# A change to a kernel

A Trainium2 kernel in raw Bass. Each change is traced through the code before it is run; then its result is given, and at the end why.

## The inputs

From the reference program:

~~~python
kernel_name = 'mk_decoder_postln_d2_seqx_r8_53abc7'
~~~

The reference program's inputs, by name, type and shape:

~~~text
x: float32 [32, 64, 256]
ctx_2048: float32 [32, 64, 256]
L0_attn_Wq: float32 [256, 256]
L0_attn_Wk: float32 [256, 256]
L0_attn_Wv: float32 [256, 256]
L0_attn_Wo: float32 [256, 256]
L0_attn_gamma: float32 [16]
L0_attn_beta: float32 [16]
L0_xattn_q_w: float32 [256, 256]
L0_xattn_q_b: float32 [256]
L0_xattn_k_w: float32 [256, 256]
L0_xattn_k_b: float32 [256]
L0_xattn_v_w: float32 [256, 256]
L0_xattn_v_b: float32 [256]
L0_xattn_k_img_w: float32 [256, 256]
L0_xattn_k_img_b: float32 [256]
L0_xattn_v_img_w: float32 [256, 256]
L0_xattn_v_img_b: float32 [256]
L0_xattn_o_w: float32 [256, 256]
L0_xattn_o_b: float32 [256]
L0_xattn_norm_q_w: float32 [256]
L0_xattn_norm_k_w: float32 [256]
L0_xattn_norm_k_img_w: float32 [256]
L0_ffn_Wg: float32 [16, 256]
L0_ffn_W1: float32 [16, 176, 256]
L0_ffn_W3: float32 [16, 176, 256]
L0_ffn_W2: float32 [16, 256, 176]
L0_ffn_Ws1: float32 [352, 256]
L0_ffn_Ws3: float32 [352, 256]
L0_ffn_Ws2: float32 [256, 352]
L1_attn_Wq: float32 [256, 256]
L1_attn_Wk: float32 [256, 64]
L1_attn_Wv: float32 [256, 64]
L1_attn_Wo: float32 [256, 256]
L1_xattn_Wq: float32 [256, 256]
L1_xattn_Wk: float32 [256, 256]
L1_xattn_Wv: float32 [256, 256]
L1_ffn_rw1: float32 [256, 128]
L1_ffn_rw2: float32 [128, 8]
L1_ffn_w1: float32 [8, 256, 1024]
L1_ffn_b1: float32 [8, 1024]
L1_ffn_w2: float32 [8, 1024, 256]
L1_ffn_b2: float32 [8, 256]
~~~

## The kernel

This version passes the check below. Parts that the changes do not touch are left out, as marked.

~~~python
import concourse.bass as bass
from concourse import mybir
from contextlib import ExitStack
import numpy as np
F32 = mybir.dt.float32
U32 = mybir.dt.uint32
ACT = mybir.ActivationFunctionType
ALU = mybir.AluOpType
AX = mybir.AxisListType.X
BATCH, SEQ, DIM = 32, 64, 256
TOKENS = BATCH * SEQ
P = 128
TILES = TOKENS // P
# ... lines 14 to 16 left out
KC = DIM // P
# ... lines 18 to 22 left out
E1, I1, TOP1 = 8, 1024, 2
# ... lines 24 to 27 left out
class Event:
# ... lines 29 to 35 left out
    def prime(self, engine):
        engine.sem_inc(self.sem, self.per * self.step)
# ... lines 38 to 41 left out
        self.sem, self.per, self.k = es.enter_context(nc.semaphore(name)), per, 0
# ... lines 43 to 49 left out
    def __init__(self, sem, k=0):
        self.sem, self.k = sem, k
# ... lines 52 to 57 left out
class Ring:
# ... lines 59 to 78 left out
    def skip(self, engine, count, g, first, end):
        a, b = self.at[first] if first else 0, self.at[end] if end else len(self.uses)
        before, n = (sum(count is self.full or self.emptied[e] is count for _, e in part)
                     for part in (self.uses[:a], self.uses[a:b]))
# ... lines 83 to 86 left out
        engine.sem_inc(count.sem, n)
# ... lines 88 to 99 left out
def settle(engine, passed):
    engine.sem_inc(passed, 1)
# ... lines 102 to 104 left out
    last = max(lag for _, lag in stages)
# ... lines 106 to 135 left out
def core_pe(nc, pe, g, c, ring, still, masked, S, OB, weights, turned, values, O, OT, ident, out_product,
            fill=None):
    hc = c.h // KC
    for step in range(TG + c.lag + 2):
        if step < TG:
            t = step
            for b in range(c.nb):
# ... lines 143 to 151 left out
                m, lo = divmod(8 * b, hc)
# ... lines 153 to 229 left out
def mask_bank(nc, act, dst, src, hm, c, b, which):
    m, lo = divmod(8 * b, c.h // KC)
# ... lines 232 to 246 left out
    def __init__(self, es, nc, fx, x, continues=None):
        self.fx = fx
# ... lines 249 to 281 left out
def softmax_act(nc, act, g, c, ring, S, W, WT, OT, scale, empty=None):
    for step in range(TG + c.lag + 1):
        if step < TG:
            for b in range(2):
                act.wait_ge(c.s_used.sem, c.s_used.at(g, 2 * step + b))
                part = W[:, step % 2, 8 * b:8 * b + 8, :]
                nc.scalar.activation(part, part, ACT.Exp, scale=scale).then_inc(c.p_ready.sem, 1)
# ... lines 289 to 305 left out
        last = nc.tensor.transpose(ring.bank(name)[:, m * P:(m + 1) * P], src, ident[:])
# ... lines 307 to 310 left out
        last = nc.tensor.matmul(dst, stills[i], movings[i], start=i == 0, stop=i == n - 1)
# ... lines 312 to 314 left out
def layer0(nc, es, io, fx):
    PJ, SB, OB = fx.PJ, fx.SB, fx.OB
# ... lines 317 to 319 left out
    fx.linear_core, fx.softmax_core = la, xa
# ... lines 321 to 329 left out
    ahead = [((n, t), e) for n, e in (("la_qk", "D"), ("xa_k", "D"), ("la_v", "A")) for t in range(TG)]
# ... lines 331 to 353 left out
    fx.norms = (ln1, ln2)
# ... lines 355 to 357 left out
    with ExitStack() as mem:
        def sb(name, shape):
            return mem.enter_context(nc.sbuf_tensor("l0_" + name, shape, F32))
# ... lines 361 to 374 left out
        W, WT = sb("W", [P, 2, H16, SEQ]), sb("WT", [P, 2, H16 // 2, P])
# ... lines 376 to 389 left out
        with nc.Block() as block:
            @block.sync
            def _(sp):
# ... lines 393 to 418 left out
                for dst, done, n in ((fx.xs[SHARED * TOKENS:, :], fx.slots_zeroed, fx.NS0),
                                     (fx.xs1[TOKENS:, :], fx.slots_zeroed1, fx.NS1)):
                    sp.dma_start(dst.rearrange("(n p) d -> p n d", p=P),
                                 fx.zeros[:].unsqueeze(1).broadcast_to([P, n, DIM])).then_inc(done, 16)
            @block.gpsimd
            def _(pool):
# ... lines 425 to 427 left out
                for a in range(2):
                    half = slice(a * SEQ, (a + 1) * SEQ)
# ... lines 430 to 456 left out
            def _(act):
# ... lines 458 to 460 left out
                def inputs(g):
# ... lines 462 to 467 left out
                    for t in range(TG):
                        name = ("la_v", t)
                        ring.wait_full(act, g - 1, name)
                        for s in range(PER):
                            half = slice(s * SEQ, (s + 1) * SEQ)
# ... lines 473 to 479 left out
                def group(g):
# ... lines 481 to 484 left out
                    for step in range(TG + la.lag + 2):
                        if step < TG:
                            for b in range(la.nb):
                                act.wait_ge(la.s_used.sem, la.s_used.at(g, step * la.nb + b))
                                part = W[:, step % 2, 8 * b:8 * b + 8, :]
                                nc.scalar.activation(part, part, ACT.Square, scale=0.25).then_inc(la.p_ready.sem, 1)
# ... lines 491 to 532 left out
            def _(dve):
# ... lines 534 to 547 left out
                def inputs(g, chain, at):
                    for t in range(TG):
                        name = ("la_qk", t)
                        ring.wait_full(dve, g - 1, name)
                        nc.vector.tensor_tensor(QB[:, t, :].rearrange("p (n o) -> p n o", o=P),
                                                ring.bank(name)[:].rearrange("p (n o) -> p n o", o=P),
                                                cb[:].unsqueeze(1).broadcast_to([P, 4, P]),
                                                ALU.add).then_inc(emptied["D"].sem, 1)
# ... lines 556 to 559 left out
                    for t in range(TG):
                        name = ("xa_k", t)
                        ring.wait_full(dve, g - 1, name)
                        nc.vector.tensor_tensor(QB2[:, t, DIM:2 * DIM], ring.bank(name)[:, 0:DIM], kb[:],
                                                ALU.add).then_inc(emptied["D"].sem, 1)
# ... lines 565 to 573 left out
                def group(g):
                    def residual(name, t, old, norm):
                        ring.wait_full(dve, g, (name, t))
                        nc.vector.tensor_tensor(X[:, t, :], ring.bank((name, t))[:, 0:DIM], old,
                                                ALU.add).then_inc(emptied["D"].sem, 1)
# ... lines 579 to 582 left out
                    for step in range(TG + la.lag + 3):
# ... lines 584 to 590 left out
                        for name, t in la.fillers.get(step, []):
                            bank = ring.bank((name, t))
                            if name == "xa_v":
                                ring.wait_full(dve, g, (name, t))
                                for a in range(2):
                                    half = slice(a * SEQ, (a + 1) * SEQ)
# ... lines 597 to 617 left out
                    for n, t in xq_steps:
                        if n == "xa_q":
                            ring.wait_full(dve, g, (n, t))
                            nc.vector.tensor_tensor(QB2[:, t, 0:DIM], ring.bank((n, t))[:, 0:DIM], qb[:],
                                                    ALU.add).then_inc(emptied["D"].sem, 1)
# ... lines 623 to 772 left out
class Route:
    def __init__(self, es, nc, mem, kept, x, e, k, groups, slot_tiles, first_tile,
# ... lines 775 to 777 left out
        sb = lambda n, shape, dt=F32: mem.enter_context(nc.sbuf_tensor(x + n, shape, dt))
# ... lines 779 to 795 left out
        self.texp = sb("texp", [P, first_tile + slot_tiles], I32)
        sem = lambda n: es.enter_context(nc.semaphore(x + n))
        self.shifted, self.exped = sem("shifted"), sem("exped")
        self.counted = sem("counted")
        self.placed = sem("placed")
# ... lines 801 to 818 left out
    def on_dve(self, nc, dve, logits, tri, last_first, thresholds, tile_row, rank_bank, total_bank):
# ... lines 820 to 897 left out
        v.tensor_copy(self.texp[:, self.first_tile:], self.texpf[:]).then_inc(self.placed, 1)
# ... lines 899 to 910 left out
def follows(ahead, k):
    return ahead is None or ahead >= k
def moe0(nc, es, io, fx):
# ... lines 914 to 916 left out
    with ExitStack() as mem:
        def sb(name, shape, dt=F32):
            return mem.enter_context(nc.sbuf_tensor("m0_" + name, shape, dt))
        def sem(name):
            return es.enter_context(nc.semaphore("m0_" + name))
# ... lines 922 to 924 left out
        XG, XGT = sb("XG", [P, 4, DIM]), sb("XGT", [P, 2, KC * P])
        SG, H, HT = sb("SG", [P, 2, I0]), sb("H", [P, 2, I0]), sb("HT", [P, 2, 2, P])
# ... lines 927 to 929 left out
        BT, BH, BU, BY = fx.PJ, fx.SB[0:2], fx.SB[2:4], fx.OB
# ... lines 931 to 934 left out
        u_full, gate, h_done = sem("u_full"), sem("gate"), sem("h_done")
        ht_full, ht_used = sem("ht_full"), sem("ht_used")
        y_full, y_used = sem("y_full"), sem("y_used")
        stored = [sem(f"stored{b}") for b in range(2)]
        with nc.Block() as block:
            @block.sync
            def _(sp):
                for b in range(2):
                    sp.sem_inc(stored[b], 16)
                def load(j, b):
                    sp.wait_ge(t_full, j + 1)
                    sp.dma_start(XG[:, b, :], fx.xs[bass.ds(j * P, P), :]).then_inc(ld_x[b], 16)
# ... lines 947 to 950 left out
                sp.dma_start(W2A[:, E0:EALL, :], io["w2"][0:P, E0:EALL, :]).then_inc(ld_sh, 16)
                sp.dma_start(W2B[0:KI, E0:EALL, :], io["w2"][P:I0, E0:EALL, :]).then_inc(ld_sh, 16)
# ... lines 953 to 955 left out
                sp.dma_start(W2A[:, 0:E0, :], io["w2"][0:P, 0:E0, :]).then_inc(ld_w, 16)
                sp.dma_start(W2B[0:KI, 0:E0, :], io["w2"][P:I0, 0:E0, :]).then_inc(ld_w, 16)
                for j in range(4, 7):
                    load(j, j % 4)
                def step(j, b, ahead):
# ... lines 961 to 963 left out
                    sp.dma_start(fx.ys[bass.ds(j * P, P), :], Y[:, b % 2, :]).then_inc(stored[b % 2], 16)
# ... lines 965 to 968 left out
            def _(pool):
                pool.wait_ge(ld_xd, 16)
                pool.wait_ge(fx.slots_zeroed, 16)
                pool.wait_ge(r.placed, 1)
# ... lines 973 to 978 left out
            def _(act):
                r.on_act(nc, act)
                def rows(j, b):
                    act.wait_ge(t_full, j + 5)
                    nc.scalar.activation(XGT[:, b % 2, :], BT[b % 2][:, 0:KC * P], ACT.Copy).then_inc(t_used, 1)
                def silu(j, b):
                    act.wait_ge(u_full, j + 1)
                    nc.scalar.activation(SG[:, b % 2, :], BU[b % 2][:, 0:I0], ACT.Silu).then_inc(gate, 1)
                def turned_product(j, b):
                    act.wait_ge(ht_full, j + 1)
                    nc.scalar.activation(HT[:, b % 2, 0, :], BH[b % 2][:, 0:P], ACT.Copy)
                    nc.scalar.activation(HT[0:KI, b % 2, 1, :], BH[b % 2][0:KI, P:2 * P], ACT.Copy).then_inc(ht_used, 1)
# ... lines 991 to 1005 left out
            def _(dve):
# ... lines 1007 to 1010 left out
                def product(j, b):
                    dve.wait_ge(gate, j + 1)
                    nc.vector.tensor_tensor(H[:, b % 2, :], BU[b % 2][:, I0:IW], SG[:, b % 2, :],
                                            ALU.mult).then_inc(h_done, 1)
# ... lines 1015 to 1024 left out
            def _(pe):
                pe.sem_inc(t_full, 4)
                r.on_pe(nc, pe, fx.before, fx.ones, BH[0], BH[1])
                def expert(j):
                    return pe.value_load(r.texp[0:1, bass.ds(j, 1)], min_val=0, max_val=EALL - 1)
# ... lines 1030 to 1035 left out
                def gate_up(j, b):
# ... lines 1037 to 1041 left out
                    last.then_inc(u_full, 1)
                def turn_product(j, b):
                    pe.wait_ge(h_done, j + 1)
                    nc.tensor.transpose(BH[b % 2][:, 0:P], H[:, b % 2, 0:P], fx.ident[:])
                    nc.tensor.transpose(BH[b % 2][0:KI, P:2 * P], H[:, b % 2, P:I0], fx.ident[:]).then_inc(ht_full, 1)
                def step(j, b, ahead):
                    if follows(ahead, 3):
                        rows(j + 3, (b + 3) % 4)
                    if follows(ahead, 2):
                        gate_up(j + 2, b + 2)
                    if follows(ahead, 1):
                        turn_product(j + 1, b + 1)
                    e = expert(j)
                    if not follows(ahead, 2):
                        pe.wait_ge(y_used, j - 1)
                    pe.wait_ge(ht_used, j + 1)
                    nc.tensor.matmul(BY[b % 2][:, 0:DIM], HT[:, b % 2, 0, :], W2A[:, bass.ds(e, 1), :],
                                     start=True, stop=False)
                    nc.tensor.matmul(BY[b % 2][:, 0:DIM], HT[0:KI, b % 2, 1, :], W2B[0:KI, bass.ds(e, 1), :],
                                     start=False, stop=True).then_inc(y_full, 1)
                def routed():
                    pe.wait_ge(r.placed, 1)
# ... lines 1064 to 1073 left out
def layer1(nc, es, io, fx):
    PJ, SB, OB = fx.PJ, fx.SB, fx.OB
# ... lines 1076 to 1107 left out
    with ExitStack() as mem:
        def sb(name, shape, dt=F32):
            return mem.enter_context(nc.sbuf_tensor("l1_" + name, shape, dt))
        wq, wk, wv, wo = sb("wq", [P, KC, DIM]), sb("wk", [P, KC, DIM]), sb("wv", [P, KC, SEQ]), sb("wo", [P, KC, DIM])
        xwq, xwkv = sb("xwq", [P, KC, DIM]), sb("xwkv", [P, KC, 2 * DIM])
        rw1, rw2 = sb("rw1", [P, KC, P]), sb("rw2", [P, E1])
# ... lines 1114 to 1122 left out
        W, WT = sb("W", [P, 2, H32, SEQ]), sb("WT", [P, 2, H16 // 2, P])
# ... lines 1124 to 1132 left out
        with nc.Block() as block:
            @block.sync
            def _(sp):
# ... lines 1136 to 1139 left out
                with sp.Fori(0, GROUPS) as g:
                    ring.wait_filled_before(sp, g, ("xb_v", TG - 1))
                    sp.dma_start(CT[:], io["cT"][:, bass.ds(g * GTOK, GTOK)].rearrange(
                        "(m p) t -> p m t", p=P)).then_inc(ld_c.sem, 16)
                    sp.wait_ge(combined.sem, combined.at(g, -1))
                    for dst, src, first in ((XIN[:], fx.xs, 0), (SH[:, 0], fx.ys, 0), (SH[:, 1], fx.ys, TOKENS)):
                        sp.dma_start(dst, src[bass.ds(g * GTOK + first, GTOK), :].rearrange(
                            "(t p) d -> p t d", p=P)).then_inc(ld_r.sem, 16)
            @block.gpsimd
            def _(pool):
                def gather(g):
                    pool.wait_ge(combined.sem, combined.at(g, -1))
                    nc.gpsimd.tensor_copy(slots[:], fx.pos0[:, bass.ds(g * TG, TG), :]).then_inc(slots_read.sem, 1)
                    pool.wait_ge(slots_read.sem, slots_read.at(g, 0))
                    settle(pool, fx.pool_passed)
                    for t in range(TG):
                        for k in range(TOP0):
                            pool.indirect_dma_start(
                                out=GA[:, t, k, :], out_offset=None, in_=fx.ys,
                                in_offset=bass.IndirectOffsetOnAxis(ap=slots[:, t, k:k + 1], axis=0),
# ... lines 1160 to 1167 left out
                for a in range(2):
                    half = slice(a * SEQ, (a + 1) * SEQ)
                    nc.gpsimd.memset(VS[half, :, :, :, a * 17 + 16:a * 17 + 17].rearrange(
                        "p t s j o -> p (t s) j o"), 1.0)
                    last = nc.gpsimd.memset(VX[half, :, :, a * 9 + 8:a * 9 + 9], 1.0)
# ... lines 1173 to 1189 left out
            def _(act):
# ... lines 1191 to 1193 left out
                with act.Fori(0, GROUPS) as g:
# ... lines 1195 to 1199 left out
                    def empty(name, t):
# ... lines 1201 to 1203 left out
                        for s in range(PER):
                            half = slice(s * SEQ, (s + 1) * SEQ)
                            last = nc.scalar.activation(VX[half, t, :, s * 9:s * 9 + 8],
                                                        heads(ring.bank((name, t))[half, 0:DIM], H32), ACT.Copy)
# ... lines 1208 to 1216 left out
                    for t in range(TG):
                        name = ("sa_v", t)
                        ring.wait_full(act, g, name)
                        for a in range(2):
                            half = slice(a * SEQ, (a + 1) * SEQ)
                            last = nc.scalar.activation(
                                VS[half, t, :, :, a * 17:a * 17 + 16].rearrange("p s (v i) d -> p (s v) i d", i=2),
                                ring.bank(name)[half, 0:PER * SEQ].rearrange("p (v d) -> p v d", d=16).unsqueeze(
                                    2).broadcast_to([SEQ, PER * 4, 2, 16]), ACT.Copy)
# ... lines 1226 to 1252 left out
                    act.dma_start(fx.xs1[bass.ds(g * GTOK, GTOK), :].rearrange(
                        "(t p) d -> p t d", p=P), X[:]).then_inc(kept_x.sem, 16)
                    ring.wait_full(act, g, ("r1_h", 0))
                    nc.scalar.activation(HR[:], ring.bank(("r1_h", 0))[:], ACT.Gelu).then_inc(emptied["A"].sem, 1)
                act.wait_ge(kept_x.sem, 16 * (GROUPS + 1))
            @block.vector
            def _(dve):
                emptied["D"].prime(dve)
                combined.prime(dve)
                def combine(g, chain, at):
                    chain.link(dve, at, nc.vector.tensor_scalar(weight[:], fx.wt0[:, bass.ds(g * TG, TG), :],
                                                                1.0, None, ALU.mult))
                    dve.wait_ge(ld_r.sem, ld_r.at(g, 0))
                    chain.link(dve, at, nc.vector.tensor_tensor(XN[:], XIN[:], SH[:, 0], ALU.add))
                    chain.link(dve, at, nc.vector.tensor_tensor(XN[:], XN[:], SH[:, 1], ALU.add))
                    dve.wait_ge(gathered.sem, gathered.at(g, TG - 1))
                    for k in range(TOP0):
                        for t in range(TG):
                            last = nc.vector.scalar_tensor_tensor(out=XN[:, t, :], in0=GA[:, t, k, :],
                                                                  scalar=weight[:, t, k:k + 1], in1=XN[:, t, :],
                                                                  op0=ALU.mult, op1=ALU.add)
# ... lines 1274 to 1279 left out
                def group(g, more):
                    def residual(name, t, norm, order):
# ... lines 1282 to 1285 left out
                        nc.vector.tensor_tensor(x, y, x, ALU.add).then_inc(emptied["D"].sem, 1)
                        ring.wait_emptied(dve, g, (name, t))
                        norm.moments(nc, dve, g, t, X[:, t, :], st, mv, dve_chain)
                    def head_sums(n, name, squares):
                        for t in range(TG):
                            ring.wait_emptied(dve, g, (name, t))
                            last = nc.vector.tensor_reduce(SS[:, n, t, :], heads(squares[:, t, :], H32), AX, ALU.add)
# ... lines 1293 to 1314 left out
                    for n, values, done in ((0, QN, qn), (1, KN, kn)):
                        for t in range(TG):
                            nc.vector.tensor_tensor(heads(values[:, t, :], H32), heads(values[:, t, :], H32),
                                                    R[:, n, t, :].unsqueeze(2).broadcast_to([P, H32, D32]),
# ... lines 1319 to 1332 left out
                    nc.vector.tensor_scalar(fx.LG1[:, bass.ds(g * TG, TG), :],
                                            ring.bank(name)[:, 0:TG * E1].rearrange("p (t e) -> p t e", e=E1),
# ... lines 1335 to 1342 left out
            def _(pe):
                full.prime(pe)
                pe.wait_ge(ld_n, NLOADS + 16)
                with pe.Fori(0, GROUPS) as g:
# ... lines 1347 to 1349 left out
                    def turn_rows(name, t, done, src):
                        ring.before_fill(pe, g, (name, t))
                        pe.wait_ge(done.sem, done.at(g, t))
                        turn(nc, pe, g, ring, (name, t), [src[:, t, m * P:(m + 1) * P] for m in range(KC)], fx.ident)
# ... lines 1354 to 1369 left out
                    def context(name, t):
                        if (name, t) == ("xb_k", 0):
                            pe.wait_ge(ld_c.sem, ld_c.at(g, 0))
                        lo = DIM if name == "xb_v" else 0
                        fill(name, t, chunks(CT, t), [xwkv[:, m, lo:lo + DIM] for m in range(KC)], DIM)
                    def out_sa(bank, t):
                        return product(nc, bank[:, 0:DIM], chunks(OT, t), [wo[:, m, :] for m in range(KC)])
                    core_pe(nc, pe, g, sa, ring, QKT[:, 0:KC], KM, SB, OB, WS, WT, VS, O, OT, fx.ident, out_sa,
# ... lines 1378 to 1388 left out
                    def out_xb(bank, t):
                        for a in range(2):
                            last = nc.tensor.transpose(bank[:, a * P:(a + 1) * P], OT[:, a, t * P:(t + 1) * P],
                                                       fx.ident[:])
                        return last
                    core_pe(nc, pe, g, xb, ring, KT, QM, SB, OB, W, None, VX, O, OT, fx.ident, out_xb)
# ... lines 1395 to 1397 left out
                    fill("r1_h", 0, [rw1[:, m, :] for m in range(KC)], [XT[:, m, :] for m in range(KC)], GTOK)
                    name = ("r1_logit", 0)
                    ring.before_fill(pe, g, name)
                    ring.wait_emptied(pe, g, ("r1_h", 0))
                    for t in range(TG):
                        last = nc.tensor.matmul(ring.bank(name)[:, t * E1:(t + 1) * E1], HR[:, t * P:(t + 1) * P],
                                                rw2[:], start=True, stop=True)
                    last.then_inc(full.sem, 1)
def moe1(nc, es, io, fx):
    NS, CH = fx.NS1, I1 // P
    E2 = 2 * E1
    HALF, HC = I1 // 2, CH // 2
    with ExitStack() as kept:
        def keep(name, shape):
            return kept.enter_context(nc.sbuf_tensor("m1_" + name, shape, F32))
        def sem(name):
            return es.enter_context(nc.semaphore("m1_" + name))
        AC, ZB = keep("AC", [P, TILES, E2]), keep("ZB", [P, DIM])
        z_done = sem("z_done")
        with ExitStack() as mem:
            def sb(name, shape):
# ... lines 1419 to 1429 stand in the diff
                at[0] += n
# ... lines 1431 to 1437 stand in the diff
            BT, BU, BH, BY = fx.PJ, fx.SB[0:2], fx.SB[2:4], fx.OB
            ld_s, ld_xd = sem("ld_s"), sem("ld_xd")
            ld_w1 = [sem(f"ld_w1_{i}") for i in range(E1 // 2)]
            ld_w2 = [sem(f"ld_w2_{e}") for e in range(E1)]
            w1_in = sem("w1_in")
            sent = sem("sent")
            ld_x = [sem(f"ld_x{b}") for b in range(4)]
# ... lines 1445 to 1452 stand in the diff
                @block.sync
                def _(sp):
                    for b in range(2):
                        sp.sem_inc(stored[b], 16)
                    for dst, src in ((b1T, io["b1T"]), (eye, io["eye"])):
                        sp.dma_start(dst[:], src).then_inc(ld_s, 16)
                    sp.dma_start(b2[0:E2, :], io["b2"]).then_inc(ld_s, 16)
# ... lines 1460 to 1466 stand in the diff
                        sp.dma_start(w2[:, e], io["m1_w2"][:, e]).then_inc(ld_w2[e], 16)
                    sp.wait_ge(sent, 16 * TILES * TOP1)
                    def load(j, b):
                        sp.wait_ge(t_full, j + 1)
                        sp.dma_start(XG[:, b, :], fx.xs1[bass.ds(TOKENS + j * P, P), :]).then_inc(ld_x[b], 16)
                    for j in range(4):
                        load(j, j)
                    for e in range(2, E1):
                        load_w1(e)
                    for j in range(4, 6):
                        load(j, j % 4)
                    def step(j, b, ahead):
                        if follows(ahead, 6):
                            load(j + 6, (b + 2) % 4)
                        sp.wait_ge(y_used, j + 1)
                        sp.dma_start(fx.ys1[bass.ds(j * P, P), :], Y[:, b % 2, :]).then_inc(stored[b % 2], 16)
                    tile_pipeline(sp, step, NS)
                    for b in range(2):
                        sp.wait_ge(stored[b], 16 + 8 * NS)
                @block.gpsimd
                def _(pool):
                    pool.wait_ge(ld_xd, 16)
                    pool.wait_ge(fx.slots_zeroed1, 16)
                    pool.wait_ge(r.placed, 1)
                    for t in range(TILES):
                        for k in range(TOP1):
                            pool.indirect_dma_start(
# ... lines 1494 to 1518 stand in the diff
                    dve.wait_ge(ld_s, 48)
# ... lines 1520 to 1526 stand in the diff
                    do(dve, nc.vector.tensor_reduce(
                        used[:], BU[1][:, 0:TOP1 * TILES * E1].rearrange("p (k t e) -> p k e t", k=TOP1, t=TILES), AX,
                        ALU.max))
                    do(dve, nc.vector.tensor_scalar(used[:], used[:], 0.0, None, ALU.is_gt))
                    for k in range(TOP1):
                        weight = r.wt[:, :, k].unsqueeze(2).broadcast_to([P, TILES, E1])
                        for lo, x, op in ((0, used[:, k].unsqueeze(1).broadcast_to([P, TILES, E1]), ALU.add),
                                          (E1, r.hot[:, k], ALU.subtract)):
                            out = AC[:, :, lo:lo + E1]
                            if k == 0 and op == ALU.add:
                                do(dve, nc.vector.tensor_tensor(out, x, weight, ALU.mult))
                                continue
                            do(dve, nc.vector.tensor_tensor(term[:], x, weight, ALU.mult))
                            if k == 0:
                                do(dve, nc.vector.tensor_scalar(out, term[:], -1.0, None, ALU.mult))
                            else:
                                do(dve, nc.vector.tensor_tensor(out, out, term[:], op))
                    def expert(j):
                        return dve.value_load(r.texp[0:1, bass.ds(j, 1)], min_val=0, max_val=E1 - 1)
                    def bias(j, b):
# ... lines 1547 to 1555 stand in the diff
                        dve.wait_ge(y_full, j + 1)
                        dve.wait_ge(stored[b % 2], 8 * (j + (2 - b % 2)))
                        nc.vector.tensor_copy(Y[:, b % 2, :], BY[b % 2][:, 0:DIM]).then_inc(y_used, 1)
                    dve.wait_ge(z_full, 1)
                    nc.vector.tensor_tensor(ZB[0:E2, :], BY[1][0:E2, 0:DIM], b2[0:E2, :], ALU.add).then_inc(z_done, 1)
                    bias(0, 0)
                    tile_pipeline(dve, step, NS)
# ... lines 1563 to 1568 stand in the diff
                    pe.wait_ge(z_parts, 1)
                    for e in range(E1):
                        pe.wait_ge(ld_w2[e], 16)
                        for c in range(CH):
                            last = nc.tensor.matmul(BY[1][0:E2, 0:DIM], GB[:, e, c, :], w2[:, e, c, :],
                                                    start=e == 0 and c == 0, stop=e == E1 - 1 and c == CH - 1)
                    last.then_inc(z_full, 1)
                    pe.wait_ge(z_done, 1)
                    pe.wait_ge(r.placed, 1)
                    def expert(j):
                        return pe.value_load(r.texp[0:1, bass.ds(j, 1)], min_val=0, max_val=E1 - 1)
                    def rows(j, b):
                        pe.wait_ge(ld_x[b], 4 * (j - b) + 16)
                        for m in range(KC):
                            last = nc.tensor.transpose(BT[b % 2][:, m * P:(m + 1) * P],
                                                       XG[:, b, m * P:(m + 1) * P], fx.ident[:])
                        last.then_inc(t_full, 1)
                    def up(j, b):
                        e = expert(j)
# ... lines 1588 to 1612 stand in the diff
                        last.then_inc(y_full, 1)
                    rows(0, 0)
                    rows(1, 1)
                    up(0, 0)
                    tile_pipeline(pe, step, NS)
        PAIRS, AHEAD = TILES // 2, 4
        gathered = [sem(f"gathered{i}") for i in range(AHEAD)]
        ld_xd = sem("ld_x_again")
        ac_full, ac_used = sem("ac_full"), sem("ac_used")
# ... lines 1622 to 1627 left out
        with ExitStack() as mem:
            def sb(name, shape):
                return mem.enter_context(nc.sbuf_tensor("fin_" + name, shape, F32))
# ... lines 1631 to 1635 left out
            with nc.Block() as block:
                @block.gpsimd
                def _(pool):
                    for p in range(PAIRS):
                        if p >= AHEAD:
                            pool.wait_ge(gathered[p % AHEAD], 32 * TOP1 * (p // AHEAD))
                        for t in range(2 * p, 2 * p + 2):
                            for k in range(TOP1):
                                pool.indirect_dma_start(
                                    out=GA[:, t, k, :], out_offset=None, in_=fx.ys1,
                                    in_offset=bass.IndirectOffsetOnAxis(ap=fx.pos1[:, t, k:k + 1], axis=0),
# ... lines 1647 to 1656 left out
                def _(act):
                    for g in range(GROUPS):
                        act.wait_ge(ac_full, g + 1)
                        nc.scalar.activation(ACT_T[0:E2, g, :], turned_banks[g][0:E2, :], ACT.Copy).then_inc(ac_used, 1)
# ... lines 1661 to 1665 left out
                def _(dve):
# ... lines 1667 to 1674 left out
                    for p in range(PAIRS):
                        dve.wait_ge(rest_full, p // 2 + 1)
                        do(dve, nc.vector.tensor_tensor(X[:, pair(p)], banks[p][:].rearrange("p (t d) -> p t d", t=2),
                                                        X[:, pair(p)], ALU.add))
                        dve.wait_ge(gathered[p % AHEAD], 32 * TOP1 * (p // AHEAD + 1))
                        for k in range(TOP1):
                            for t in range(2 * p, 2 * p + 2):
                                last = nc.vector.scalar_tensor_tensor(
                                    out=X[:, t, :], in0=GA[:, t, k, :], scalar=fx.wt1[:, t, k:k + 1], in1=X[:, t, :],
                                    op0=ALU.mult, op1=ALU.add)
# ... lines 1685 to 1695 left out
                def _(pe):
                    for g in range(GROUPS):
                        for t in range(TG):
                            last = nc.tensor.transpose(turned_banks[g][0:E2, t * P:(t + 1) * P],
                                                       AC[:, g * TG + t, :], fx.ident[:])
                        last.then_inc(ac_full, 1)
                    for g in range(GROUPS):
                        pe.wait_ge(ac_used, max(g + 1, min(2 * g - 1, GROUPS)))
                        for t in range(TG):
                            last = nc.tensor.matmul(banks[2 * g + t // 2][:, t % 2 * DIM:(t % 2 + 1) * DIM],
                                                    ACT_T[0:E2, g, t * P:(t + 1) * P], ZB[0:E2, :], start=True, stop=True)
# ... lines 1707 to 1709 left out
def decoder(nc, io):
    es = ExitStack()
    with es:
        fx = Fixed()
        def sb(name, shape):
            return es.enter_context(nc.sbuf_tensor(name, shape, F32))
        banks = [es.enter_context(nc.psum_tensor(f"bank{i}", [P, 512], F32)) for i in range(8)]
        fx.PJ, fx.SB, fx.OB = banks[0:2], banks[2:6], banks[6:8]
        fx.ident, fx.ones = sb("ident", [P, P]), sb("ones", [P, P])
        fx.cmask = sb("cmask", [P, SEQ])
        fx.cneg = sb("cneg", [P, SEQ])
        fx.hm16 = sb("hm16", [P, 8])
        fx.hm8 = sb("hm8", [P, 16])
        fx.neghalf, fx.epsln, fx.epsrms = sb("neghalf", [P, 1]), sb("epsln", [P, 1]), sb("epsrms", [P, 1])
        fx.NS0 = -(-((TOKENS * TOP0 + E0 * (P - 1)) // P) // 4) * 4
        fx.NS1 = -(-((TOKENS * TOP1 + E1 * (P - 1)) // P) // 4) * 4
        rows = SHARED * TOKENS + fx.NS0 * P
        fx.xs, fx.ys = (nc.dram_tensor(n, (rows, DIM), F32).ap() for n in ("xs", "ys"))
        fx.xs1, fx.ys1 = (nc.dram_tensor(n, (rows, DIM), F32).ap() for n, rows in
                          (("xs1", TOKENS + fx.NS1 * P), ("ys1", fx.NS1 * P)))
        fx.tri = sb("tri", [P, NGRP, NGRP])
        fx.last_first = sb("last_first", [P, E0])
        fx.before = sb("before", [P, P])
        fx.thresholds = sb("thresholds", [P, TILES])
        fx.tile_row = sb("tile_row", [P, fx.NS0])
        fx.zeros = sb("zeros", [P, DIM])
        fx.slots_zeroed = es.enter_context(nc.semaphore("slots_zeroed"))
        fx.slots_zeroed1 = es.enter_context(nc.semaphore("slots_zeroed1"))
        fx.LG, fx.LG1 = sb("LG", [P, TILES, E0]), sb("LG1", [P, TILES, E1])
        (fx.pos0, fx.wt0), (fx.pos1, fx.wt1) = (
            (es.enter_context(nc.sbuf_tensor(n + "pos", [P, TILES, k], U32)), sb(n + "wt", [P, TILES, k]))
            for n, k in (("r0_", TOP0), ("r1_", TOP1)))
        fx.ready = es.enter_context(nc.semaphore("constants"))
        fx.READY = 15 * 16
        fx.dve_passed, fx.pool_passed = (es.enter_context(nc.semaphore(n)) for n in ("dve_passed", "pool_passed"))
        with nc.Block() as block:
            @block.scalar
            def _(act):
                for dst, src in ((fx.ident, io["ident"]), (fx.ones, io["ones"]), (fx.cmask, io["cmask"]), (fx.cneg, io["cneg"]),
# ... lines 1749 to 1757 left out
def layouts(a):
    f = np.float32
    ar = {}
    x, c = a["x"].reshape(TOKENS, DIM), a["ctx_2048"].reshape(TOKENS, DIM)
    ar["x"], ar["xT"], ar["cT"] = x, x.T, c.T
    ar["la_wq"], ar["la_wk"], ar["la_wv"] = a["L0_attn_Wq"], a["L0_attn_Wk"], a["L0_attn_Wv"].T
    ar["la_wo"] = a["L0_attn_Wo"].T.reshape(8, 2, 16, DIM).transpose(1, 0, 2, 3).reshape(DIM, DIM)
    ar["gb"] = np.stack([np.tile(a["L0_attn_gamma"], 8), np.tile(a["L0_attn_beta"], 8)], 1)
    ar["xa_wq"], ar["xa_wk"], ar["xa_wo"] = a["L0_xattn_q_w"].T, a["L0_xattn_k_img_w"].T, a["L0_xattn_o_w"].T
    ar["xa_wv"] = a["L0_xattn_v_img_w"].T.reshape(DIM, 8, 2, 16).transpose(0, 2, 1, 3).reshape(DIM, DIM)
    vb = a["L0_xattn_v_img_b"].reshape(8, 2, 16).transpose(1, 0, 2).reshape(2, 1, P)
    ar["vb"] = np.tile(vb, (1, SEQ, 1)).reshape(P, P)
    for n, k in (("qb", "q_b"), ("kb", "k_img_b"), ("ob", "o_b"), ("nq", "norm_q_w"), ("nk", "norm_k_img_w")):
        ar[n] = np.tile(a["L0_xattn_" + k][None, :], (P, 1))
    ar["wg"] = a["L0_ffn_Wg"].T
    p, q = np.arange(P)[:, None], np.arange(SEQ)[None, :]
    ar["ident"], ar["ones"] = np.eye(P, dtype=f), np.ones((P, P), f)
    ar["cmask"] = (p % SEQ <= q).astype(f)
    ar["cneg"] = np.where(q <= p % SEQ, f(0), f(NEG)).astype(f)
    ar["hm16"] = (p // 16 == np.arange(8)).astype(f)
    ar["hm8"] = (p // 8 == np.arange(16)).astype(f)
    ar["neghalf"], ar["epsln"], ar["epsrms"] = (np.full((P, 1), v, f) for v in (-0.5, EPS_LN, EPS_RMS))
    e = np.arange(NGRP)
    ar["last_first"] = np.tile(np.arange(E0, 0, -1, dtype=f), (P, 1))
    ar["tri"] = np.tile((e[None, :] < e[:, None]).astype(f), (P, 1, 1))
    t = np.arange(P)
    ar["before"] = (t[:, None] < t[None, :]).astype(f)
    ar["thresholds"] = np.tile(np.arange(TILES, dtype=f) * P, (P, 1))
    ar["tile_row"] = np.tile(np.arange(-(-((TOKENS * TOP0 + E0 * (P - 1)) // P) // 4) * 4, dtype=f), (P, 1))
    ar["zeros"] = np.zeros((P, DIM), f)
    ar["sa_wq"], ar["sa_wv"], ar["sa_wo"] = a["L1_attn_Wq"], a["L1_attn_Wv"], a["L1_attn_Wo"]
    ar["sa_wk"] = np.repeat(a["L1_attn_Wk"].reshape(DIM, 4, 1, 16), 4, 2).reshape(DIM, DIM)
    kv = np.concatenate([a["L1_xattn_Wk"], a["L1_xattn_Wv"]])
    ar["xb_wq"], ar["xb_wkv"] = a["L1_xattn_Wq"].T, np.concatenate([kv[0::2], kv[1::2]]).T
    ar["rw1"], ar["rw2"] = a["L1_ffn_rw1"], a["L1_ffn_rw2"]
    both = [np.concatenate([a["L0_ffn_" + n], a["L0_ffn_" + m].reshape(SHARED, I0, DIM)]) for n, m in
            (("W1", "Ws1"), ("W3", "Ws3"))]
    w13 = np.concatenate(both, 1)
    ar["w13"] = w13.transpose(2, 0, 1).reshape(KC, P, EALL, 2 * I0)
    w2 = np.concatenate([a["L0_ffn_W2"], a["L0_ffn_Ws2"].reshape(DIM, SHARED, I0).transpose(1, 0, 2)])
# ... lines 1798 to 1804 stand in the diff
    ar["centre"] = (np.eye(P) - (p // 16 == np.arange(P) // 16) / 16).astype(f)
    return {k: np.ascontiguousarray(v) for k, v in ar.items()}
def kernel(**inputs):
    import concourse.bacc as _bacc
    from concourse.bass_utils import run_bass_kernel_spmd as _run
    arrays = layouts({k: np.asarray(v) for k, v in inputs.items()})
    nc = _bacc.Bacc("TRN2", target_bir_lowering=False, num_devices=1)
    io = {}
    for name, v in arrays.items():
        io[name] = nc.dram_tensor("in_" + name, v.shape, mybir.dt.from_np(v.dtype), kind="ExternalInput").ap()
# ... lines 1815 to 1818 left out
~~~

## The check

Each version is built for the chip and then run in the instruction-level simulator with its race detector on. The run must end, and the outputs must be finite and agree with the reference within bounds. A version can fail by a data race, a semaphore race, a deadlock, NaN or inf, wrong values, a read of memory that it has not written, or a refusal by the build. The simulator fills memory that was never written with NaN and refuses most reads of bytes that still belong to an earlier tile.

## Change 1, to the kernel above

~~~diff
--- before.py
+++ after.py
@@ -1419,11 +1419,11 @@
                 return mem.enter_context(nc.sbuf_tensor("m1_" + name, shape, F32))
             r = Route(es, nc, mem, (fx.pos1, fx.wt1), "r1_", E1, TOP1, 0, NS, 0, TOKENS)
             w1, w2 = sb("w1", [P, KC, E1, I1]), sb("w2", [P, E1, CH, DIM])
-            b1 = sb("b1", [P, E1, I1])
             b1T, b2 = sb("b1T", [P, E1, CH]), sb("b2", [P, DIM])
+            g1T = sb("g1T", [P, E1, CH])
             eye = sb("eye", [P, E1, E2])
             GB = sb("GB", [P, E1, CH, E2])
-            work = sb("work", [P, 4 * DIM + 2 * KC * P + I1 + 2 * I1 + 2 * DIM])
+            work = sb("work", [P, 4 * DIM + 2 * KC * P + 2 * I1 + 2 * DIM])
             XD = work[:, 0:TILES * DIM].rearrange("p (t d) -> p t d", t=TILES)
             at = [0]
             def part(n):
@@ -1431,7 +1431,6 @@
                 return work[:, at[0] - n:at[0]]
             XG = part(4 * DIM).rearrange("p (b d) -> p b d", b=4)
             XGT = part(2 * KC * P).rearrange("p (b d) -> p b d", b=2)
-            H = part(I1)
             HT = part(2 * I1).rearrange("p (b c q) -> p b c q", b=2, c=CH)
             Y = part(2 * DIM).rearrange("p (b d) -> p b d", b=2)
             used, term = sb("used", [P, TOP1, E1]), sb("term", [P, TILES, E1])
@@ -1445,8 +1444,7 @@
             z_gelu, z_parts, z_full = sem("z_gelu"), sem("z_parts"), sem("z_full")
             used_full = sem("used_full")
             t_full, t_used = sem("t_full"), sem("t_used")
-            u_full, h_done = sem("u_full"), sem("h_done")
-            ht_full, ht_used = sem("ht_full"), sem("ht_used")
+            u_full, h_done, h_gelu = sem("u_full"), sem("h_done"), sem("h_gelu")
             y_full, y_used = sem("y_full"), sem("y_used")
             stored = [sem(f"stored{b}") for b in range(2)]
             with nc.Block() as block:
@@ -1460,7 +1458,6 @@
                     sp.dma_start(XD, fx.xs1[0:TOKENS, :].rearrange("(t p) d -> p t d", p=P)).then_inc(ld_xd, 16)
                     def load_w1(e):
                         sp.dma_start(w1[:, :, e, :], io["m1_w1"][:, :, e, :]).then_inc(ld_w1[e // 2], 16)
-                        sp.dma_start(b1[:, e, :], io["b1"][:, e, :]).then_inc(ld_w1[e // 2], 16)
                     load_w1(0)
                     load_w1(1)
                     for e in range(E1):
@@ -1494,25 +1491,29 @@
                                 out=fx.xs1, out_offset=bass.IndirectOffsetOnAxis(ap=r.row[:, t, k:k + 1], axis=0),
                                 in_=XD[:, t, :], in_offset=None).then_inc(sent, 16)
                     for i in range(E1 // 2):
-                        pool.wait_ge(ld_w1[i], 64)
+                        pool.wait_ge(ld_w1[i], 32)
                         pool.sem_inc(w1_in, 2)
                 @block.scalar
                 def _(act):
                     r.on_act(nc, act)
                     act.wait_ge(ld_s, 48)
-                    nc.scalar.activation(b1T[:], b1T[:], ACT.Gelu).then_inc(z_gelu, 1)
+                    nc.scalar.activation(g1T[:], b1T[:], ACT.Gelu).then_inc(z_gelu, 1)
                     def rows(j, b):
                         act.wait_ge(t_full, j + 5)
                         nc.scalar.activation(XGT[:, b % 2, :], BT[b % 2][:, 0:KC * P], ACT.Copy).then_inc(t_used, 1)
+                    def gelu(j, b):
+                        for i in range(2):
+                            act.wait_ge(h_done, 2 * j + i + 3)
+                            half = HT[:, b % 2, i * HC:(i + 1) * HC, :].rearrange("p c q -> p (c q)")
+                            nc.scalar.activation(half, half, ACT.Gelu).then_inc(h_gelu, 1)
                     def step(j, b, ahead):
                         if follows(ahead, 2):
                             rows(j + 2, b)
-                        for i in range(2):
-                            act.wait_ge(ht_full, 2 * j + i + 1)
-                            nc.scalar.activation(HT[:, b % 2, i * HC:(i + 1) * HC, :].rearrange("p c q -> p (c q)"),
-                                                 BH[i][:], ACT.Gelu).then_inc(ht_used, 1)
+                        if follows(ahead, 1):
+                            gelu(j + 1, b + 1)
                     rows(0, 0)
                     rows(1, 1)
+                    gelu(0, 0)
                     tile_pipeline(act, step, NS)
                 @block.vector
                 def _(dve):
@@ -1520,7 +1521,7 @@
                     r.on_dve(nc, dve, fx.LG1[:], fx.tri[:], fx.last_first[:, 0:E1], fx.thresholds[:], fx.tile_row[:], BH[0], BH[1])
                     do = r.steps
                     dve.wait_ge(z_gelu, 1)
-                    nc.vector.tensor_tensor(GB[:], b1T[:].unsqueeze(3).broadcast_to([P, E1, CH, E2]),
+                    nc.vector.tensor_tensor(GB[:], g1T[:].unsqueeze(3).broadcast_to([P, E1, CH, E2]),
                                             eye[:].unsqueeze(2).broadcast_to([P, E1, CH, E2]),
                                             ALU.mult).then_inc(z_parts, 1)
                     dve.wait_ge(used_full, 1)
@@ -1547,9 +1548,11 @@
                         e = expert(j)
                         for i in range(2):
                             dve.wait_ge(u_full, 2 * j + i + 1)
-                            nc.vector.tensor_tensor(H[:, i * HALF:(i + 1) * HALF].unsqueeze(1), BU[i][:].unsqueeze(1),
-                                                    b1[:, bass.ds(e, 1), i * HALF:(i + 1) * HALF],
-                                                    ALU.add).then_inc(h_done, 1)
+                            nc.vector.tensor_tensor(
+                                HT[:, b % 2, i * HC:(i + 1) * HC, :].unsqueeze(1),
+                                BU[i][:].rearrange("p (o c q) -> p o c q", o=1, c=HC),
+                                b1T[:, bass.ds(e, 1), i * HC:(i + 1) * HC].unsqueeze(3).broadcast_to([P, 1, HC, P]),
+                                ALU.add).then_inc(h_done, 1)
                     def step(j, b, ahead):
                         if follows(ahead, 1):
                             bias(j + 1, b + 1)
@@ -1563,6 +1566,7 @@
                 @block.tensor
                 def _(pe):
                     pe.sem_inc(t_full, 4)
+                    pe.sem_inc(h_done, 2)
                     r.on_pe(nc, pe, fx.before, fx.ones, BH[0], BH[1])
                     nc.tensor.matmul(BU[1][:, 0:TOP1 * TILES * E1], fx.ones[:], r.hot[:].rearrange("p k t e -> p (k t e)"),
                                      start=True, stop=True).then_inc(used_full, 1)
@@ -1588,25 +1592,23 @@
                         pe.wait_ge(t_used, j + 1)
                         pe.wait_ge(w1_in, e + 1)
                         for i in range(2):
-                            for m in range(KC):
-                                last = nc.tensor.matmul(BU[i][:], XGT[:, b % 2, m * P:(m + 1) * P],
-                                                        w1[:, m, bass.ds(e, 1), i * HALF:(i + 1) * HALF],
-                                                        start=m == 0, stop=m == KC - 1)
+                            pe.wait_ge(h_done, 2 * j + i + 1)
+                            for c in range(HC):
+                                lo = (i * HC + c) * P
+                                for m in range(KC):
+                                    last = nc.tensor.matmul(BU[i][:, c * P:(c + 1) * P],
+                                                            w1[:, m, bass.ds(e, 1), lo:lo + P],
+                                                            XGT[:, b % 2, m * P:(m + 1) * P],
+                                                            start=m == 0, stop=m == KC - 1)
                             last.then_inc(u_full, 1)
                     def step(j, b, ahead):
                         if follows(ahead, 2):
                             rows(j + 2, (b + 2) % 4)
-                        for i in range(2):
-                            pe.wait_ge(h_done, 2 * j + i + 1)
-                            for c in range(HC):
-                                lo = (i * HC + c) * P
-                                last = nc.tensor.transpose(BH[i][:, c * P:(c + 1) * P], H[:, lo:lo + P], fx.ident[:])
-                            last.then_inc(ht_full, 1)
                         if follows(ahead, 1):
                             up(j + 1, b + 1)
                         e = expert(j)
                         for i in range(2):
-                            pe.wait_ge(ht_used, 2 * j + i + 1)
+                            pe.wait_ge(h_gelu, 2 * j + i + 1)
                             for c in range(i * HC, (i + 1) * HC):
                                 last = nc.tensor.matmul(BY[b % 2][:, 0:DIM], HT[:, b % 2, c, :],
                                                         w2[:, bass.ds(e, 1), c, :], start=c == 0, stop=c == CH - 1)
@@ -1798,7 +1800,6 @@
     ar["w2"] = w2.transpose(2, 0, 1)
     ar["m1_w1"] = a["L1_ffn_w1"].reshape(E1, KC, P, I1).transpose(2, 1, 0, 3)
     ar["m1_w2"] = a["L1_ffn_w2"].reshape(E1, I1 // P, P, DIM).transpose(2, 0, 1, 3)
-    ar["b1"] = np.tile(a["L1_ffn_b1"][None], (P, 1, 1))
     ar["b1T"] = a["L1_ffn_b1"].reshape(E1, I1 // P, P).transpose(2, 0, 1)
     ar["b2"] = np.concatenate([a["L1_ffn_b2"], np.zeros((E1, DIM), f)])
     ar["eye"] = np.tile(np.concatenate([np.eye(E1, dtype=f)] * 2, 1), (P, 1, 1))
~~~

### Trace

1. Hunks in order.
- `b1` [P,8,1024] goes, `g1T` [P,8,8] comes, and `work` shrinks by I1.
- Part `H` goes, so HT and Y move down.
- Semaphores `ht_full` and `ht_used` go; `h_gelu` comes.
- The b1 DMA goes, and the pool wait falls from 64 to 32.
- ACT: the bias Gelu writes `g1T`. A new `gelu(j, b)` works in place on HT, one tile ahead.
- DVE: GB reads `g1T`. `bias` writes HT from BU plus a broadcast of b1T.
- PE: primes `h_done` by 2, `up` swaps its operands and waits on h_done, the transposes of H go, and y waits on h_gelu.
- Host: `ar["b1"]` goes.

2. Layout of `work`. The size is 1024 + 512 + 2048 + 512 = 4096 columns. XG is 0:1024, XGT 1024:1536, HT 1536:3584, Y 3584:4096. XD needs TILES*DIM = 16*256 = 4096, so it fits exactly. Y used to start at 4608, beyond XD, and now lies on XD. Can Y or HT be written while the scatters still read XD? `sp.wait_ge(sent, 16 * TILES * TOP1)` demands the full total of 32 DMAs before the first `load`. XG then feeds rows, up, u_full, bias and y_full, and only then `Y` is written. Every write to the overlaid parts therefore stands behind that wait.

3. Weight loads. Each `ld_w1[e // 2]` gets one DMA for each of two experts, 16 + 16 = 32. `pool.wait_ge(ld_w1[i], 32)` is the full total, so partial counts of two DMAs cannot satisfy it. `w1_in` still rises by 2 per pair, and `pe.wait_ge(w1_in, e + 1)` is unchanged.

4. Bias tables. `ld_s` receives 48 from b1T, eye and b2. ACT waits 48 before reading b1T and writes all of g1T with z_gelu. DVE waits z_gelu before GB reads g1T, and DVE itself has `dve.wait_ge(ld_s, 48)`. The later `bias` needs raw b1T. Does anything still overwrite it? The Gelu's destination is now g1T, so b1T stays raw.

5. Value of `up`. The Trainium skill (TensorE) gives a matmul as lhsT.T @ rhs. The stationary operand is w1[:, m, e, lo:lo+128], [128,1,128], and the moving one is XGT[:, b%2, m*128:...], [128 dims, 128 tokens]. The output is [128 hidden, 128 tokens] in BU[i][:, c*128:(c+1)*128]. For i=1, c=3, lo = 7*128 = 896, ending at 1024. Hidden index lo+p meets b1T[p, e, i*4+c], since b1T is `reshape(E1, 8, P).transpose(2, 0, 1)`. HT chunk i*4+c then meets w2[:, e, i*4+c, :], laid out by the same chunking. The values agree with the former transpose.

6. Accumulation flags. Four groups share bank BU[i], each m=0 start and m=1 stop. The skill's PSUM page says a start clears the written bits of the whole bank and not the data. Chunk c's two matmuls are finished before chunk c+1's start, so no open group loses its bits. Output is 128 columns, four of them fill 512.

7. New operands. The DVE output is HT[...].unsqueeze(1), [P,1,4,128]; BU rearranged with o=1, c=4 gives [P,1,4,128]; the b1T broadcast gives [P,1,4,128] with inner step 0. Each has three free dims, as many as GB's multiply needs with extents 8, 8 and 16. One input is PSUM, one SBUF, the output fp32 SBUF; legal. The moving side no longer has the register offset; the stationary side has. It has a single contiguous run of 128 elements per partition, within the 128-column stationary size. The printed code has no other stationary operand with a register offset, and the Trainium skill does not say it is barred. This remains a small build uncertainty.

8. h_done arithmetic. The prime gives 2; bias(j, i) brings it to 2j+i+3.
- up(0): waits 1 and 2, met by the prime.
- up(1): waits 3 and 4, which are bias(0,0) and bias(0,1).
- up(20): waits 41 and 42, which bias(19) reaches: 38+0+3 = 41, then 42.
- gelu(0): waits 3, 4; gelu(39) waits 81, 82, the last totals for NS = 40.
So BU[i] is overwritten only after its last DVE read, and Gelu reads HT after the add. Two engines now increment h_done. Can the DVE's increment precede the prime? DVE needs `u_full` first, raised by a PE matmul that follows `pe.wait_ge(h_done, 1)`, and the prime of 2 is one increment ahead of that on PE. They are ordered.

9. First use of BU[1]. The router's product is read there by `tensor_reduce`. PE waits `z_done`, raised after that reduce and its `do` steps, before rows and up(0). The same wait covers BY[1] with ZB. No bank is shared at the start.

10. HT reuse. bias(j+2) writes HT[j%2] in DVE step j+1. DVE step j waited `y_full, j + 1`, which is the y matmul of j, itself behind h_gelu 2j+2. Both the in-place Gelu and PE's reads are thus over. PE's y(j) half i waits h_gelu 2j+i+1, exactly gelu(j,i).

11. BY and Y reuse. y(j) writes BY[j%2], last read by DVE's copy of j-2. DVE queue order puts that copy in step j-2 and bias(j) in step j-1, and it is a strict FIFO. In step j-1, DVE's bias(j) stands behind it with h_done, then Gelu, then h_gelu. The old chain h_done, ht_full, ht_used had the same root, so the removed waits leave no gap. Y still waits on `stored`.

12. XGT and BT. ACT rows(j+2) waits t_full j+7 = 4 + (j+3), raised by PE rows(j+2), queued after up(j); matmuls complete in order, so XGT[j%2] is free. BT[j%2] was released by up(j)'s t_used j+1 wait.

13. Cycle check. PE: rows0, rows1, up0, rows2, up1 (needs bias0), y0 (needs gelu0). DVE: bias0, bias1 (needs up1), y copy 0. ACT: rows0, rows1, gelu0, rows2, gelu1 (needs bias1). No one needs a later item of another. Last trip, j=39: follows drops rows and up, PE waits h_gelu 79 and 80, which gelu(39) supplied in ACT step 38. It ends.

14. Forecast. No fault follows from the printed lines. The riskiest access is DVE's direct write into HT two tiles on, closed by `dve.wait_ge(y_full, j + 1)` of the preceding step; next is Y lying on XD, closed by the `sent` wait. The remaining doubt is the register-offset stationary operand. A pass is expected.

Verdict before the run: it passes the check (chance of passing: 88 in 100).

### Result

The version was refused by the build.

~~~text
AssertionError: a register-held lhsT / LDWEIGHTS address is not supported with float32 operands
  line 1759, in decoder: moe1(nc, es, io, fx)
  line 1566, in moe1: @block.tensor
  line 1618, in _: up(0, 0)
  line 1599, in up: last = nc.tensor.matmul(BU[i][:, c * P:(c + 1) * P],
~~~

## Trying a fix

The build refuses a float32 stationary operand whose address is held in a register. The innermost line, 1599, is the matmul in `up`, reached through `up(0, 0)` at 1618. Change 1 swapped its operands, so `w1[:, m, bass.ds(e, 1), lo:lo + P]`, with `e` from `value_load`, became lhsT. Step 7 raised this operand only as a doubt. The printed `w2` and `W2A`/`W2B` products keep their register slices on the moving side, so they need no repair. A repair must give `up` a fixed weight address while its output stays hidden-major. DVE already loads `e` and uses it in an operand, so it can copy the chosen expert into a fixed tile. The copy must wait for `w1_in` and for the previous `up`, and PE must wait for the copy.

~~~diff
--- before.py
+++ after.py
@@ -1422,4 +1422,5 @@
             b1T, b2 = sb("b1T", [P, E1, CH]), sb("b2", [P, DIM])
             g1T = sb("g1T", [P, E1, CH])
+            w1e = sb("w1e", [P, KC, I1])
             eye = sb("eye", [P, E1, E2])
             GB = sb("GB", [P, E1, CH, E2])
@@ -1440,4 +1441,5 @@
             ld_w2 = [sem(f"ld_w2_{e}") for e in range(E1)]
             w1_in = sem("w1_in")
+            w1e_full = sem("w1e_full")
             sent = sem("sent")
             ld_x = [sem(f"ld_x{b}") for b in range(4)]
@@ -1547,4 +1549,6 @@
                     def bias(j, b):
                         e = expert(j)
+                        dve.wait_ge(w1_in, e + 1)
+                        nc.vector.tensor_copy(w1e[:].unsqueeze(2), w1[:, :, bass.ds(e, 1), :]).then_inc(w1e_full, 1)
                         for i in range(2):
                             dve.wait_ge(u_full, 2 * j + i + 1)
@@ -1589,7 +1593,6 @@
                         last.then_inc(t_full, 1)
                     def up(j, b):
-                        e = expert(j)
                         pe.wait_ge(t_used, j + 1)
-                        pe.wait_ge(w1_in, e + 1)
+                        pe.wait_ge(w1e_full, j + 1)
                         for i in range(2):
                             pe.wait_ge(h_done, 2 * j + i + 1)
@@ -1598,5 +1601,5 @@
                                 for m in range(KC):
                                     last = nc.tensor.matmul(BU[i][:, c * P:(c + 1) * P],
-                                                            w1[:, m, bass.ds(e, 1), lo:lo + P],
+                                                            w1e[:, m, lo:lo + P],
                                                             XGT[:, b % 2, m * P:(m + 1) * P],
                                                             start=m == 0, stop=m == KC - 1)
~~~

The stationary slice is now fixed. `bias(j)` copies only after `bias(j - 1)` waited for `u_full` 2j, so `up(j - 1)` has finished reading `w1e`; `up(j)` waits for count j + 1. DVE copies before waiting on that product, so no cycle forms. The tile takes 8 KiB per partition against 32 KiB freed by `b1`, and one semaphore is added where `ht_full` and `ht_used` went. The remaining risks are the register wait on DVE and a fault hidden behind the refusal. Chance of passing: 86 in 100.

The patched version passed the check.

The run confirms that a fixed `w1e` slice as the stationary operand is accepted and that the copy's waits suffice for the checker; the patched version was not run on a chip. The patch cures the fault and keeps the hidden-major product. It gives up reading `w1` in place: DVE copies 2048 elements per partition for each tile, and with one `w1e` that copy cannot overlap the preceding `up`.

## Why change 1 failed

The rule is the message's: with float32 operands the build takes no stationary address from a register. No count or schedule matters. In the first kernel the register-offset slice of `w1`, 512 columns wide, was the moving operand of `up`, and the stationary one was `XGT[:, b % 2, m * P:(m + 1) * P]`, whose address is fixed. That arrangement kept the lines clear of the refusal.

On a chip. The build refuses this version, so no program exists and nothing reaches a chip.

The trace in hindsight. Step 7 stood at the fault and passed over it. It wrote that the stationary side now has the register offset, checked that the run is 128 contiguous elements within the 128-column size, and left "a small build uncertainty". Legality was assumed where no rule had been found.

The step's own observation was the warning. The printed matmuls that passed with a register-loaded expert index had it on the moving side: `w1` in the first kernel, `w2` in the y matmul, and `W2A` and `W2B` in `moe0`, where `HT` is stationary. Change 1 was the first to put `bass.ds(e, 1)` in the lhsT position, with F32 data. The exact prohibition stands in the message, but the move into a new operand role was visible before the run and deserved more than a residual doubt in step 14. That step's forecast was false: it expected a pass and named DVE's write into `HT` as the riskiest access.

To carry over. Check the lhsT of every float32 matmul that a change adds or rewrites for an address held in a register, such as a `bass.ds` offset built from a loaded value: the build refuses it there, while the passing code carried it on the moving operand. A swap of the operands is one way to bring it in.
